# A change to a kernel

A Trainium2 kernel in Tile for eight cores. Each change is traced through the code before it is run; then its result is given, and at the end why.

## The inputs

From the reference program:

~~~python
kernel_name = 'mk_adj_preln_d2_adj_r2_505a44'
~~~

The reference program's inputs, by name, type and shape, before any split over the cores:

~~~text
x: bfloat16 [4096, 256]
adj: bfloat16 [4096, 4096]
L0_gnn_weight: bfloat16 [256, 256]
L0_gnn_bias: bfloat16 [256]
L0_gnn_node_w: bfloat16 [256, 1]
L0_gnn_edge_w: bfloat16 [256, 256]
L1_gnn_W: bfloat16 [256, 256]
~~~

## The kernel

This version passes the check below.

~~~python
import concourse.bass as bass
from concourse.libnrt import PhysicalAddress, get_dma_mask_from_physical, logical_to_physical_core_id
from concourse import mybir
BF = mybir.dt.bfloat16
F = mybir.dt.float32
ACT = mybir.ActivationFunctionType
OP = mybir.AluOpType
AX = mybir.AxisListType
NEG_BIG = -9000000000000000.0
EPS = 1e-10
CLIP = 1.0 - 1e-07
G8 = [list(range(8))]
def input_shard_spec():
    c = ("core_a", "core_b", "hbm")
    return {"x": (c, None), "adj": (c, None)}
class Order:
    def __init__(self, t0, engines):
        self.free = {e: t0 for e in engines}
        self.ev = {}
        self.ch = []
        self.n = 0
        self.now = t0
        self.log = []
    def add(self, gen, prio=0, at=0.0):
        self.ch.append([gen, prio, at, None, self.n])
        self.n += 1
    def done(self, key, extra=0.0):
        self.ev[key] = self.now + extra
    def dma(self, cost, key=None, extra=0.0, lag=0.0):
        self.free["M"] = max(self.free["M"], self.now + lag) + cost
        if key:
            self.ev[key] = self.free["M"] + extra
    def step(self, c, arg=None):
        try:
            c[3] = c[0].send(arg)
            if c[3][0] != "w" and isinstance(c[3][0], str):
                c[3] = (c[3],)
        except StopIteration:
            c[3] = None
            return False
        return True
    def run(self):
        live = []
        while live or self.ch:
            for c in self.ch:
                self.now = c[2]
                if self.step(c):
                    live.append(c)
            self.ch = []
            best = None
            for c in live:
                ok = True
                while ok and c[3][0] == "w" and c[3][1] in self.ev:
                    self.now = c[2] = max(c[2], self.ev[c[3][1]])
                    ok = self.step(c)
                if not ok or c[3][0] == "w":
                    continue
                for o in c[3]:
                    st = max(c[2], self.free[o[0]])
                    q = (st, c[1], st + o[1], c[4], c, o)
                    if len(c[3]) > 1 and o is not c[3][0] and st + o[1] >= first:
                        continue
                    if o is c[3][0]:
                        first = st + o[1]
                        mine = q
                    else:
                        mine = q
                st = mine[0]
                if best is None or st < best[0] - SLACK or (st < best[0] + SLACK and (c[1], st, c[4]) < (best[1], best[0], best[3])):
                    best = mine
            live = [c for c in live if c[3] is not None]
            if not live and not self.ch:
                break
            if best is None:
                assert self.ch, [c[3] for c in live]
                continue
            st, _, end, _, c, o = best
            self.free[o[0]] = end
            self.log.append((st, o[1], o[0], c[0].__name__))
            self.now = c[2] = end + o[2]
            if not self.step(c, o[0]):
                live.remove(c)
SLACK = 0.05
PRIO = {
    "mask0.0": 4.62, "score0.0": 49.47, "turn0.0": 27.95, "mask0.1": -17.66, "score0.1": 37.13, "turn0.1": -56.84,
    "mask0.2": 10.7, "score0.2": 33.3, "turn0.2": 11.98, "mask0.3": 20.44, "score0.3": 32.78, "turn0.3": -14.91,
    "expo0": -26.01, "attend0": 27.14, "chain0": 16.75, "scales0": -72.54, "mask1.0": 30.33, "score1.0": -11.82,
    "turn1.0": 168.56, "mask1.1": 7.38, "score1.1": 12.86, "turn1.1": 166.91, "mask1.2": 21.33, "score1.2": 16.33,
    "turn1.2": 110.33, "mask1.3": -9.23, "score1.3": 24.36, "turn1.3": 101.3, "expo1": -52.1, "attend1": 53.48,
    "chain1": -64.37, "scales1": 25.88, "mask2.0": 22.34, "score2.0": 81.77, "turn2.0": 46.65, "mask2.1": 21.63,
    "score2.1": 62.32, "turn2.1": 72.47, "mask2.2": 75.57, "score2.2": 26.55, "turn2.2": 73.59, "mask2.3": 58.36,
    "score2.3": 22.88, "turn2.3": 110.19, "expo2": -51.44, "attend2": 0.6, "chain2": 55.04, "scales2": -77.81,
    "mask3.0": -15.09, "score3.0": 58.77, "turn3.0": 101.8, "mask3.1": -24.21, "score3.1": 34.5, "turn3.1": 121.87,
    "mask3.2": -66.07, "score3.2": -2.65, "turn3.2": 188.07, "mask3.3": -119.21, "score3.3": 44.09, "turn3.3": 149.69,
    "expo3": 35.44, "attend3": 129.25, "chain3": -28.52, "scales3": -9.49, "resid": 33.01, "nodes": 14.74,
    "agg": 74.24,
}
FUSED = [(2, 3), (2, 2), (3, 1), (3, 0), (2, 0)]
SEQ = ["T2", "T3", "T0", "T1"]
def kernel(tc, ins, outs):
    nc = tc.nc
    v, s, g, pe = nc.vector, nc.scalar, nc.gpsimd, nc.tensor
    x, adj = ins["x"], ins["adj"]
    out = outs[0]
    s.preload_act_table_set("natural_log_exp_and_others")
    with tc.sbuf_pool(name="sb", bufs=1) as sb, tc.sbuf_pool(name="ov", bufs=1) as ov, tc.sbuf_pool(name="wk", bufs=2) as wk, \
            tc.psum_pool(name="pse", bufs=2) as pse, tc.psum_pool(name="pst", bufs=2) as pst, \
            tc.psum_pool(name="pso", bufs=1) as pso, tc.psum_pool(name="psm", bufs=1) as psm, \
            tc.manual_schedule(engines={mybir.EngineType.Pool, mybir.EngineType.SP, mybir.EngineType.PE, mybir.EngineType.DVE, mybir.EngineType.Activation}):
        xs = sb.tile([128, 4, 256], BF, name="xs")
        xv = x[:, :].rearrange("(t p) d -> p t d", p=128)
        nc.sync.dma_start(out=xs[:, 0:1, :], in_=xv[:, 0:1, :])
        nc.sync.dma_start(out=xs[:, 1:4, :], in_=xv[:, 1:4, :])
        ew = sb.tile([128, 2, 256], BF, name="ew")
        s.dma_start(out=ew[:], in_=ins["L0_gnn_edge_w"][:, :].rearrange("(k p) d -> p k d", p=128))
        adjn = [ov.tile([128, 8, 4, 128], BF, name=f"adjn{t}", offset=8192 * t) for t in range(4)]
        adjT = sb.tile([128, 32, 512], BF, name="adjT")
        def load_adj(t, lo, hi):
            nc.sync.dma_start(out=adjn[t][:, :, lo:hi, :], in_=adj[t * 128:(t + 1) * 128, :].rearrange("p (r t q) -> p r t q", r=8, t=4)[:, :, lo:hi, :])
        load_adj(0, 0, 2)
        wn = sb.tile([128, 2, 257], BF, name="wn")
        s.dma_start(out=wn[:, :, 0:256], in_=ins["L0_gnn_weight"][:, :].rearrange("(k p) d -> p k d", p=128))
        with nc.allow_non_contiguous_dma(reason="one column"):
            s.dma_start(out=wn[:, :, 256:257], in_=ins["L0_gnn_node_w"][:, :].rearrange("(k p) d -> p k d", p=128))
        load_adj(0, 2, 4)
        w1 = sb.tile([128, 2, 256], BF, name="w1")
        bias_b = sb.tile([128, 256], BF, name="bias_b")
        ident = sb.tile([128, 128], BF, name="ident")
        v.memset(ident[:], 0.0)
        g.affine_select(out=ident[:], in_=ident[:], pattern=[[-1, 128]], compare_op=OP.not_equal, fill=1.0, base=0, channel_multiplier=1)
        identf = sb.tile([128, 128], F, name="identf")
        onesf = sb.tile([128, 128], F, name="onesf")
        v.memset(onesf[:], 1.0)
        epsl = sb.tile([128, 1], F, name="epsl")
        v.memset(epsl[:], 1e-5)
        nln2 = sb.tile([128, 1], F, name="nln2")
        v.memset(nln2[:], -LN2)
        big = sb.tile([128, 1], F, name="big")
        v.memset(big[:], -NEG_BIG)
        pln2 = sb.tile([128, 1], F, name="pln2")
        v.memset(pln2[:], LN2)
        g.tensor_copy(identf[:], ident[:])
        xb = sb.tile([128, 4, 256], F, name="xb")
        x1 = xb
        h = ov.tile([128, 4, 256], BF, name="h", offset=24576)
        hT = ov.tile([128, 2, 4, 128], BF, name="hT", offset=26624)
        HT = sb.tile([128, 4, 2, 128], BF, name="HT")
        HTa = sb.tile([128, 8, 4, 2, 128], BF, name="HTa")
        S = sb.tile([128, 4, 256], BF, name="S")
        Sa = sb.tile([128, 8, 4, 256], BF, name="Sa")
        lg = sb.tile([128, 4], F, name="lg")
        lga = sb.tile([128, 8, 4], F, name="lga")
        Y = sb.tile([128, 4, 259], BF, name="Y")
        Ya = ov.tile([128, 8, 4, 260], BF, name="Ya", offset=0)
        h2T = sb.tile([128, 2, 512], BF, name="h2T")
        v.memset(Y[:, :, 258:259], 1.0)
        natt = sb.tile([128, 4], F, name="natt")
        scr = sb.tile([128, 2], BF, name="scr")
        ob = sb.tile([128, 4, 256], BF, name="ob")
        oa = HTa[:].rearrange("p r t k q -> p r t (k q)")
        od = Order(9.4, "PDAGMS")
        od.free["M"] = 14.8
        for key, at in {"x0": 10.9, "x1": 11.6, "x2": 11.6, "x3": 11.6, "adj0a": 15.3, "adj0b": 16.9, "ew": 12.3, "wn": 15.0}.items():
            od.ev[key] = at
        bias, em, mx, nm, sm, P, PT, sc, ops, mps, h2s, hps = {}, {}, {}, {}, {}, {}, {}, {}, {}, {}, {}, {}
        def W(key):
            return ("w", key)
        def start(t):
            yield W(f"x{t}")
            st = wk.tile([128, 6], F, name="st", bufs=4)
            mv = wk.tile([128, 2], F, name="mv", bufs=4)
            rl = wk.tile([128, 1], F, name="rl_a", bufs=4)
            rr = wk.tile([128, 1], F, name="rr_a", bufs=4)
            xc = wk.tile([128, 256], BF, name="xc", bufs=4)
            yield ("D", .34, .1)
            v.bn_stats(out=st[:], in_=xs[:, t, :])
            yield ("D", .07, .1)
            v.bn_aggr(out=mv[:], in_=st[:])
            yield ("A", .19, .1)
            s.activation(out=rl[:], in_=mv[:, 1:2], func=ACT.Ln, bias=epsl[:])
            yield ("D", .20, .1)
            v.tensor_scalar(out=xc[:], in0=xs[:, t, :], scalar1=mv[:, 0:1], scalar2=0.0, op0=OP.subtract, op1=OP.max)
            yield ("A", .09, .2)
            s.activation(out=rr[:], in_=rl[:], func=ACT.Exp, scale=-0.5)
            yield ("D", .20, .2)
            v.tensor_scalar(out=h[:, t, :], in0=xc[:], scalar1=rr[:], scalar2=None, op0=OP.mult)
            if t >= 2:
                yield W(f"hTe{t - 2}")
            yield ("P", .21, .2)
            tp = pst.tile([128, 8, 128], BF, name="pt")
            for k in range(2):
                pe.transpose(tp[:, k, :], h[:, t, k * 128:(k + 1) * 128], ident[:])
            yield ("D", .20, .2)
            v.tensor_copy(hT[:, :, t, :], tp[:, 0:2, :])
            od.done(f"hTe{t}")
            yield W("ew")
            if t >= 2:
                yield W(f"HT{t - 2}")
            yield ("P", .43, .2)
            hp = pse.tile([128, 2, 512], F, name="e")
            for m in range(2):
                for k in range(2):
                    pe.matmul(hp[:, m, 0:128], lhsT=ew[:, k, m * 128:(m + 1) * 128], rhs=hT[:, k, t, :], start=(k == 0), stop=(k == 1))
            yield ("A", .26, .2)
            s.copy(HT[:, t, :, :], hp[:, :, 0:128])
            od.done(f"HT{t}")
        def sup(t2):
            yield W("wn")
            yield W(f"hTe{2 * t2 + 1}")
            if t2:
                yield W("S0")
            for j in range(2):
                yield ("P", .22, .2)
                if j == 0:
                    sp = pso.tile([128, 512], F, name="o")
                    lp = psm.tile([128, 512], F, name="m")
                for k in range(2):
                    pe.matmul(sp[:, j * 256:(j + 1) * 256], lhsT=hT[:, k, 2 * t2 + j, :], rhs=wn[:, k, 0:256], start=(k == 0), stop=(k == 1))
                yield ("P", .1, .2)
                for k in range(2):
                    pe.matmul(lp[:, j:j + 1], lhsT=hT[:, k, 2 * t2 + j, :], rhs=wn[:, k, 256:257], start=(k == 0), stop=(k == 1))
            yield ("A", .48, .2)
            s.copy(S[:, 2 * t2:2 * t2 + 2, :], sp[:].rearrange("p (j d) -> p j d", j=2))
            yield ("D", .07, .2)
            v.tensor_copy(lg[:, 2 * t2:2 * t2 + 2], lp[:, 0:2])
            od.done(f"S{t2}")
        cc0 = tc.collective(replica_groups=G8, shared_outs=[HTa[:], Sa[:], lga[:]], sems=7)
        c0 = cc0.__enter__()
        def gate(dst, src):
            g.tensor_copy(dst, src)
        def sends():
            for t in range(4):
                yield W(f"HT{t}")
                yield ("G", .05, .2)
                n = c0.remote_dma_broadcast_einops(HTa[:, :, t, :, :].rearrange("p r k q -> p r (k q)"), HT[:, t, :, :].rearrange("p k q -> p (k q)"),
                                                   remote_sem=c0.sems[t], repeat="R p f -> S p R f")
                c0.wait_inc(c0.sems[t], n, acquire=[HTa[:, :, t, :, :]])
                od.dma(1.46, f"HTa{t}", .6, .2)
            for t, lo in ((1, 0), (1, 2), (2, 0), (2, 2)):
                yield ("G", .1, 0)
                gate(adjn[t][:, 0, lo, 0:2], HT[:, 3, 0, 0:2])
                load_adj(t, lo, lo + 2)
                od.dma(1.6, f"adj{t}{'ab'[lo // 2]}", 1.2, 1.0)
            yield W("S1")
            yield ("G", 1.2, 0)
            gate(scr[:], S[:, 3, 0:2])
            for _ in range(8):
                gate(scr[:], scr[:])
            for t in range(2):
                yield ("G", .05, .2)
                n = c0.remote_dma_broadcast_einops(Sa[:, :, 2 * t:2 * t + 2, :].rearrange("p r t d -> p r (t d)"), S[:, 2 * t:2 * t + 2, :].rearrange("p t d -> p (t d)"),
                                                   remote_sem=c0.sems[4 + t], repeat="R p f -> S p R f")
                c0.wait_inc(c0.sems[4 + t], n, acquire=[Sa[:, :, 2 * t:2 * t + 2, :]])
                od.dma(2.92, f"Sa{t}", .6, .2)
            yield ("G", .05, .2)
            n = c0.remote_dma_broadcast_einops(lga[:], lg[:], remote_sem=c0.sems[6], repeat="R p f -> S p R f")
            c0.wait_inc(c0.sems[6], n, acquire=[lga[:]])
            od.dma(.05, "lga", .6, .2)
            od.done("sent")
            cc0.__exit__(None, None, None)
        def loads():
            yield W("sent")
            yield ("G", .2, 0)
            gate(bias_b[:, 0:2], S[:, 3, 0:2])
            gate(w1[:, 0, 0:2], S[:, 3, 0:2])
            nc.sync.dma_start(out=bias_b[:], in_=ins["L0_gnn_bias"][:].rearrange("(o d) -> o d", o=1).to_broadcast([128, 256]))
            nc.sync.dma_start(out=w1[:], in_=ins["L1_gnn_W"][:, :].rearrange("(k p) d -> p k d", p=128))
            od.dma(.6, "bias_b", 1.2, 1.0)
            yield ("G", .1, 0)
            gate(adjn[3][:, 0, 0, 0:2], S[:, 3, 0:2])
            load_adj(3, 0, 4)
            od.dma(3.2, "adj3a", 1.2)
            od.done("adj3b", od.free["M"] + 1.2 - od.now)
            for k in SEQ:
                if k[0] == "T":
                    n = int(k[1])
                    yield ("S", .4, 0)
                    nc.sync.dma_start_transpose(out=adjT[:, :, n * 128:(n + 1) * 128], in_=adj[n * 128:(n + 1) * 128, :])
                    od.dma(3.85, f"adjT{n}", 1.4, .6)
                else:
                    t, hf = int(k[1]), int(k[3])
                    q = 4 * t + 2 * hf
                    yield W(f"wg{t}.{2 * hf}")
                    yield W(f"wg{t}.{2 * hf + 1}")
                    if q:
                        yield W(f"fl{(q - 1) // 4}.{(q - 1) % 4}")
                    if q >= 8:
                        n = q // 2 - 4
                        yield W(f"pv{n // 2}.{(n % 2) * 2 + 1}")
                    yield ("S", .4, 0)
                    PT[t, hf] = wk.tile([128, 16, 128], BF, name="PT", bufs=4)
                    nc.sync.dma_start_transpose(out=PT[t, hf][:], in_=P[t, hf][:].rearrange("p a b -> p (a b)"))
                    od.done(f"fl{t}.{2 * hf}", -.2)
                    od.done(f"fl{t}.{2 * hf + 1}", -.2)
                    od.dma(2.0, f"pt{t}.{2 * hf}", 1.4, .6)
                    od.done(f"pt{t}.{2 * hf + 1}", od.free["M"] + 1.4 - od.now)
            for n in range(4):
                yield W(f"adjT{n}")
            od.done("adjT")
        MASK = (("D", .34, .1), ("A", 1.04, .2))
        def mask(t, c):
            if t == 0:
                yield W("hTe3")
            if t >= 2:
                yield W(f"ttr{t - 2}.3")
            if c:
                yield W(f"mk{t}")
            yield W(f"adj{t}{'ab'[c // 2]}")
            e = yield MASK
            if c == 0:
                bias[t] = wk.tile([128, 4, 8, 128], BF, name="bias")
                od.done(f"mk{t}", -9)
            if e == "D":
                v.tensor_scalar(out=bias[t][:, c, :, :], in0=adjn[t][:, :, c, :], scalar1=0.0, scalar2=-NEG_BIG, op0=OP.is_le, op1=OP.mult)
            else:
                s.activation(out=bias[t][:, c, :, :], in_=adjn[t][:, :, c, :], func=ACT.Relu, scale=-1e30, bias=big[:])
            od.done(f"mask{t}.{c}")
        def resid():
            yield W("bias_b")
            for t in range(4):
                yield ("G", .62, 0)
                g.tensor_tensor(out=xb[:, t, :], in0=xs[:, t, :], in1=bias_b[:], op=OP.add)
                od.done(f"xb{t}")
        def nodes():
            yield W("S1")
            yield W("lga")
            lm = sb.tile([128, 1], F, name="lm")
            yield ("D", .1, .2)
            v.tensor_reduce(out=lm[:], in_=lga[:].rearrange("p r t -> p (r t)"), op=OP.max, axis=AX.X)
            yield ("P", .1, .2)
            mp = psm.tile([128, 512], F, name="m")
            pe.transpose(mp[0:1, 0:128], lm[:], identf[:])
            yield ("D", .15, .2)
            lm1 = sb.tile([1, 1], F, name="lm1")
            v.tensor_reduce(out=lm1[:], in_=mp[0:1, 0:128], op=OP.max, axis=AX.X, negate=True)
            yield ("P", .1, .2)
            mp2 = psm.tile([128, 512], F, name="m")
            pe.matmul(mp2[:, 0:1], lhsT=onesf[0:1, :], rhs=lm1[:], start=True, stop=True)
            yield ("D", .07, .2)
            nlm = sb.tile([128, 1], F, name="nlm")
            v.tensor_copy(nlm[:], mp2[:, 0:1])
            le = sb.tile([128, 32], F, name="le")
            les = sb.tile([128, 1], F, name="les")
            yield ("A", .2, .1)
            s.activation(out=le[:], in_=lga[:].rearrange("p r t -> p (r t)"), func=ACT.Exp, bias=nlm[:], accum_out=les[:])
            yield ("A", .1, .2)
            s.activation(out=natt[:], in_=lg[:], func=ACT.Exp, bias=nlm[:])
            yield ("P", .1, .2)
            mp3 = psm.tile([128, 512], F, name="m")
            pe.matmul(mp3[:, 0:1], lhsT=onesf[:], rhs=les[:], start=True, stop=True)
            yield ("D", .07, .1)
            rls = sb.tile([128, 1], F, name="rls")
            v.reciprocal(rls[:], mp3[:, 0:1])
            od.done("y-1")
            yield ("D", .07, .1)
            v.tensor_scalar(out=natt[:], in0=natt[:], scalar1=rls[:], scalar2=None, op0=OP.mult)
            od.done("natt")
        def score(t, c):
            q = 4 * t + c
            yield W(f"HTa{c}")
            yield W(f"HT{t}")
            if q < 2:
                yield W(f"HT{q + 2}")
            if q > 0:
                yield W(f"sc{q - 1}!")
            if q >= 2:
                yield W(f"ttr{(q - 2) // 4}.{(q - 2) % 4}")
            if q % 2 == 0 and q >= 6:
                yield W(f"ex{(q // 2 - 3) // 2}.{(q // 2 - 3) % 2}")
            yield ("P", 1.05, .2)
            od.done(f"sc{q}!")
            if c == 0:
                mx[t] = wk.tile([128, 4], F, name="mx")
            if c % 2 == 0:
                em[t, c // 2] = wk.tile([128, 2, 1024], F, name="em", bufs=3)
            ep = pse.tile([128, 2, 512], F, name="e")
            for k in range(2):
                for hf in range(2):
                    pe.matmul(ep[:, hf, :], lhsT=HT[:, t, k, :], rhs=HTa[:, hf * 4:(hf + 1) * 4, c, k, :], start=(k == 0), stop=(k == 1))
            yield W(f"mask{t}.{c}")
            yield ("D", 1.14, .1)
            v.tensor_tensor_reduce(out=em[t, c // 2][:, c % 2, :], in0=ep[:].rearrange("p a b -> p (a b)"), in1=bias[t][:, c, :, :].rearrange("p a b -> p (a b)"),
                                   scale=1.0, scalar=-3e38, op0=OP.subtract, op1=OP.max, accum_out=mx[t][:, c:c + 1])
            od.done(f"ttr{t}.{c}")
            if c == 3:
                nm[t] = wk.tile([128, 1], F, name="nm")
                yield ("D", .07, .2)
                v.tensor_reduce(out=nm[t][:], in_=mx[t][:], op=OP.max, axis=AX.X, negate=True)
                od.done(f"nm{t}")
        def expo(t):
            yield W(f"nm{t}")
            if t:
                yield W(f"ex{t - 1}.1")
            if t > 1:
                yield W(f"sc{t - 2}")
                yield W(f"o{t - 2}")
            sm[t] = wk.tile([128, 2], F, name="sm")
            for hf in range(2):
                n = 2 * t + hf - 4
                if n >= 0:
                    yield W(f"fl{n // 2}.{(n % 2) * 2 + 1}")
                yield ("A", 1.85, .2)
                P[t, hf] = wk.tile([128, 2, 1024], BF, name="P", bufs=4)
                s.activation(out=P[t, hf][:], in_=em[t, hf][:], func=ACT.Exp, bias=nm[t][:], accum_out=sm[t][:, hf:hf + 1])
                od.done(f"ex{t}.{hf}")
            yield W("natt")
            yield ("D", .07, .1)
            sc[t] = wk.tile([128, 1], F, name="sc")
            v.tensor_tensor(out=sc[t][:], in0=sm[t][:, 0:1], in1=sm[t][:, 1:2], op=OP.add)
            yield ("D", .07, .1)
            v.reciprocal(sc[t][:], sc[t][:])
            yield ("D", .07, .1)
            v.tensor_tensor(out=sc[t][:], in0=sc[t][:], in1=natt[:, t:t + 1], op=OP.mult)
            od.done(f"sc{t}")
        WEIGH = (("D", .6, .2), ("G", 2.05, .2))
        EVAC = (("A", .95, .2), ("D", .62, .2))
        banks = [q for q in range(16) if f"f{q // 4}.{q % 4 // 2}" not in SEQ]
        def turn(t, c):
            q = 4 * t + c
            yield W(f"ex{t}.{c // 2}")
            p = P[t, c // 2][:, c % 2, :].rearrange("p (r q) -> p r q", q=128)
            if (t, c) not in FUSED or f"f{t}.{c // 2}" in SEQ:
                e = yield WEIGH
                (v if e == "D" else g).tensor_tensor(out=p, in0=p, in1=adjn[t][:, :, c, :], op=OP.mult)
                od.done(f"wg{t}.{c}")
            if f"f{t}.{c // 2}" in SEQ:
                return
            b = banks.index(q)
            if b >= 2:
                yield W(f"pt{banks[b - 2] // 4}.{banks[b - 2] % 4}")
            if q % 2 == 0 and q >= 8:
                n = q // 2 - 4
                yield W(f"pv{n // 2}.{(n % 2) * 2 + 1}")
            if q:
                yield W(f"fl{(q - 1) // 4}.{(q - 1) % 4}")
            yield ("P", .55, .2)
            if c % 2 == 0:
                PT[t, c // 2] = wk.tile([128, 16, 128], BF, name="PT", bufs=4)
            tp = pst.tile([128, 8, 128], BF, name="pt")
            for r in range(8):
                pe.transpose(tp[:, r, :], P[t, c // 2][:, c % 2, r * 128:(r + 1) * 128], ident[:])
            od.done(f"fl{t}.{c}", -.2)
            dst = PT[t, c // 2][:, (c % 2) * 8:(c % 2 + 1) * 8, :]
            if (t, c) not in FUSED:
                e = yield EVAC
                (s.copy if e == "A" else v.tensor_copy)(dst, tp[:])
            else:
                yield W(f"adjT{t}")
                yield ("D", .6, .2)
                v.tensor_tensor(out=dst, in0=tp[:], in1=adjT[:].rearrange("p (r t) i -> p t r i", t=4)[:, c, :, t * 128:(t + 1) * 128], op=OP.mult)
            od.done(f"pt{t}.{c}")
        def attend(t):
            if t > 0:
                yield W(f"o{t - 1}")
            for c in range(4):
                yield W(f"pt{t}.{c}")
                yield W(f"Sa{c // 2}")
                yield ("P", 1.06, .0)
                if c == 0:
                    ops[t] = pso.tile([128, 512], F, name="o")
                for r in range(8):
                    pe.matmul(ops[t][:, 0:256], lhsT=PT[t, c // 2][:, (c % 2) * 8 + r, :], rhs=Sa[:, r, c, :], start=(c == 0 and r == 0), stop=(c == 3 and r == 7))
                od.done(f"pv{t}.{c}", .2)
        D1, A1 = ("D", .07, .13), ("A", .1, .2)
        def chain(t):
            yield W(f"pv{t}.3")
            yield W(f"sc{t}")
            yield W(f"xb{t}")
            if t > 1:
                yield W(f"Y{t - 2}")
            yield ("D", .4, .13)
            v.scalar_tensor_tensor(out=x1[:, t, :], in0=ops[t][:, 0:256], scalar=sc[t][:], in1=xb[:, t, :], op0=OP.mult, op1=OP.add)
            od.done(f"o{t}")
            st = wk.tile([128, 6], F, name="st", bufs=4)
            mv2 = wk.tile([128, 2], F, name="mv", bufs=4)
            yield ("D", .34, .13)
            v.bn_stats(out=st[:], in_=x1[:, t, :])
            yield ("D", .07, .13)
            v.bn_aggr(out=mv2[:], in_=st[:])
            od.done(f"mv{t}")
            xc = h2s[t] = wk.tile([128, 256], BF, name="xc2")
            r2 = wk.tile([128, 2], F, name="r2")
            ga = wk.tile([128, 1], F, name="ga")
            od.add(scales(t, xc, mv2, r2, ga), PRIO.get(f"scales{t}", 3), od.now)
            yield ("D", .2, .2)
            v.tensor_scalar(out=xc[:], in0=x1[:, t, :], scalar1=mv2[:, 0:1], scalar2=0.0, op0=OP.subtract, op1=OP.max)
            od.done(f"xc{t}")
            yield W(f"y{t - 1}")
            yield ("P", .13, .2)
            mp = mps[t] = psm.tile([128, 512], F, name="m")
            tp = mp[:, 256:512].bitcast(BF).rearrange("p (k q) -> p k q", q=128)
            for k in range(2):
                pe.transpose(tp[:, k, :], xc[:, k * 128:(k + 1) * 128], ident[:])
            e = yield (("D", .2, .2), ("A", .35, .2))
            (v.tensor_copy if e == "D" else s.copy)(h2T[:, :, t * 128:(t + 1) * 128], tp[:, 0:2, :])
            yield ("P", .27, .2)
            for k in range(2):
                pe.matmul(mp[:, 0:256], lhsT=h2T[:, k, t * 128:(t + 1) * 128], rhs=w1[:, k, :], start=(k == 0), stop=(k == 1))
            m2 = wk.tile([128, 1], F, name="m2")
            junk2 = wk.tile([128, 256], F, name="junk2")
            yield ("A", .37, .2)
            s.activation(out=junk2[:], in_=mp[:, 0:256], func=ACT.Square, accum_out=m2[:])
            yield W(f"r2{t}")
            yield ("D", .1, .2)
            v.tensor_scalar(out=m2[:], in0=m2[:], scalar1=r2[:, 0:1], scalar2=EPS * EPS, op0=OP.mult, op1=OP.max)
            l3 = wk.tile([128, 1], F, name="l3")
            yield A1
            s.activation(out=l3[:], in_=m2[:], func=ACT.Ln, scale=4.0)
            mn = wk.tile([128, 1], F, name="mn")
            yield ("A", .19, .2)
            s.activation(out=mn[:], in_=l3[:], func=ACT.Exp, scale=0.5, bias=nln2[:])
            nz = wk.tile([128, 1], F, name="nz")
            rz = wk.tile([128, 1], F, name="rz")
            od.add(zeros(t, mn, l3, r2, nz, rz), PRIO.get(f"scales{t}", 3), od.now)
            yield W(f"ga{t}")
            E = wk.tile([128, 2], F, name="E")
            yield ("A", .19, .2)
            s.activation(out=E[:, 0:1], in_=mn[:], func=ACT.Exp, scale=ga[:])
            yield W(f"rz{t}")
            yield D1
            v.reciprocal(E[:, 1:2], E[:, 0:1])
            cf = wk.tile([128, 1], F, name="cf")
            yield ("D", .19, 0)
            v.tensor_scalar(out=cf[:], in0=E[:, 0:1], scalar1=E[:, 1:2], scalar2=rz[:], op0=OP.subtract, op1=OP.mult)
            ch = wk.tile([128, 1], F, name="ch")
            yield ("D", .13, .0)
            v.tensor_scalar(out=ch[:], in0=E[:, 0:1], scalar1=E[:, 1:2], scalar2=-2.0, op0=OP.add, op1=OP.add)
            yield ("D", .39, .0)
            v.tensor_scalar(out=Y[:, t, 0:256], in0=mp[:, 0:256], scalar1=cf[:], scalar2=None, op0=OP.mult)
            od.done(f"y{t}")
            gm = wk.tile([128, 1], F, name="gm")
            yield ("D", .13, .13)
            v.tensor_scalar(out=gm[:], in0=ch[:], scalar1=nz[:], scalar2=1.0, op0=OP.mult, op1=OP.add)
            yield D1
            v.tensor_scalar(out=Y[:, t, 256:257], in0=gm[:], scalar1=1e-15 - 1.0, scalar2=None, op0=OP.max)
            yield ("D", .07, .2)
            v.tensor_tensor(out=Y[:, t, 257:258], in0=gm[:], in1=Y[:, t, 256:257], op=OP.subtract)
            od.done(f"Y{t}")
        def scales(t, xc, mv2, r2, ga):
            rl = wk.tile([128, 1], F, name="rl_b")
            yield ("A", .1, .0)
            s.activation(out=rl[:], in_=mv2[:, 1:2], func=ACT.Ln, bias=epsl[:])
            yield W(f"xc{t}")
            junk = wk.tile([128, 256], F, name="junk")
            n2 = wk.tile([128, 1], F, name="n2")
            yield ("A", .4, .0)
            s.activation(out=junk[:], in_=xc[:], func=ACT.Square, accum_out=n2[:])
            yield ("A", .1, .2)
            s.activation(out=r2[:, 0:1], in_=rl[:], func=ACT.Exp, scale=-1.0)
            od.done(f"r2{t}")
            yield ("D", .1, .2)
            v.tensor_scalar(out=n2[:], in0=n2[:], scalar1=r2[:, 0:1], scalar2=EPS * EPS, op0=OP.mult, op1=OP.max)
            l2 = wk.tile([128, 1], F, name="l2")
            yield A1
            s.activation(out=l2[:], in_=n2[:], func=ACT.Ln, scale=4.0)
            nn = wk.tile([128, 2], F, name="nn")
            yield ("A", .19, .1)
            s.activation(out=nn[:, 0:1], in_=l2[:], func=ACT.Exp, scale=0.5, bias=nln2[:])
            yield ("A", .19, .0)
            s.activation(out=nn[:, 1:2], in_=l2[:], func=ACT.Exp, scale=-0.5, bias=pln2[:])
            pm = wk.tile([128, 2], F, name="pm")
            yield D1
            v.tensor_scalar(out=pm[:, 1:2], in0=nn[:, 0:1], scalar1=CLIP, scalar2=1.0, op0=OP.min, op1=OP.add)
            yield ("A", .1, .0)
            s.activation(out=r2[:, 1:2], in_=rl[:], func=ACT.Exp, scale=-0.5)
            yield ("D", .07, .2)
            v.tensor_scalar(out=pm[:, 0:1], in0=pm[:, 1:2], scalar1=-1.0, scalar2=2.0, op0=OP.mult, op1=OP.add)
            lpm = wk.tile([128, 2], F, name="lpm")
            yield A1
            s.activation(out=lpm[:], in_=pm[:], func=ACT.Ln)
            yield ("D", .19, .2)
            v.tensor_scalar(out=ga[:], in0=lpm[:, 1:2], scalar1=lpm[:, 0:1], scalar2=nn[:, 1:2], op0=OP.subtract, op1=OP.mult)
            od.done(f"ga{t}")
        def zeros(t, mn, l3, r2, nz, rz):
            rm = wk.tile([128, 1], F, name="rm")
            yield ("A", .19, .2)
            s.activation(out=rm[:], in_=l3[:], func=ACT.Exp, scale=-0.5, bias=pln2[:])
            yield ("D", .07, .1)
            v.tensor_scalar(out=nz[:], in0=mn[:], scalar1=EPS, scalar2=0.5, op0=OP.is_gt, op1=OP.mult)
            yield ("D", .19, .13)
            v.tensor_scalar(out=rz[:], in0=rm[:], scalar1=nz[:], scalar2=r2[:, 1:2], op0=OP.mult, op1=OP.mult)
            od.done(f"rz{t}")
        acc = {}
        od_prio = {0: 91, 3: 92}
        def share():
            yield W("adjT")
            yield W("mask2.0")
            yield W("mask2.1")
            yield W("mask2.2")
            yield W("mask2.3")
            yield W("pt0.3")
            yield W("Y0")
            ycc = tc.collective(replica_groups=G8, shared_outs=[Ya[:]], sems=4)
            cc = ycc.__enter__()
            for t in range(4):
                yield W(f"Y{t}")
                yield ("G", .05, .5)
                n = cc.remote_dma_broadcast_einops(Ya[:, :, t, 0:259], Y[:, t, :], remote_sem=cc.sems[t], repeat="R p f -> S p R f")
                cc.wait_inc(cc.sems[t], n, acquire=[Ya[:, :, t, :]])
                if t == 3:
                    ycc.__exit__(None, None, None)
                    od.done("shared")
                od.dma(1.5, f"Ya{t}", .5, .2)
        def agg(i, t):
            yield W(f"Ya{t}")
            yield W(f"ag{i}.{t - 1}" if t else (f"ag{i - 1}.0" if i else "Ya0"))
            if t == 0:
                yield W(f"ttr3.{2 + i}" if i < 2 else f"pt{banks[i - 4] // 4}.{banks[i - 4] % 4}")
            yield ("P", 1.07, .0)
            if t == 0:
                if i < 2:
                    a = pse.tile([128, 2, 512], F, name="e")[:, 0, :]
                else:
                    a = pst.tile([128, 8, 128], BF, name="pt")[:].rearrange("p a b -> p (a b)").bitcast(F)
                acc[i] = a
            for r in range(8):
                pe.matmul(acc[i][:, 0:259], lhsT=adjT[:, r * 4 + t, i * 128:(i + 1) * 128], rhs=Ya[:, r, t, 0:259], start=(t == 0 and r == 0), stop=(t == 3 and r == 7))
            od.done(f"ag{i}.{t}")
            if t == 3:
                od.done(f"acc{i}", .2)
        def epilogue(lo, n):
            tiles = {}
            def sm(tag, w=1):
                if tag not in tiles:
                    tiles[tag] = wk.tile([128, w, n], F, name=f"{tag}_{lo}", bufs=1)
                return tiles[tag]
            def mul(o, a, b):
                v.tensor_tensor(out=o, in0=a, in1=b, op=OP.mult)
            d3 = wk.tile([128, n, 3], F, name=f"d3_{lo}", bufs=1)
            q, d, d2, rd, sq = sm("q", 2), sm("d"), sm("d2"), sm("rd"), sm("sq", 2)
            R = wk.tile([128, n, 256], F, name=f"R_{lo}", bufs=1)
            junk = wk.tile([128, 256], F, name=f"junk_{lo}", bufs=1)
            for i in range(n):
                yield W(f"acc{lo + i}")
                yield ("D", .07, .0)
                v.tensor_copy(d3[:, i, :], acc[lo + i][:, 256:259])
                yield ("A", .37, .1)
                s.activation(out=junk[:], in_=acc[lo + i][:, 0:256], func=ACT.Square, accum_out=q[:, 0, i:i + 1])
            qe = od.now + .1
            od.now -= .3
            yield D1
            v.tensor_tensor(out=d[:, 0, :], in0=d3[:, :, 0], in1=d3[:, :, 1], op=OP.add)
            od.add(signs(lo, n, sm, d3, R, q, junk), od_prio[lo] + .1, od.now)
            yield D1
            mul(d2[:], d[:], d[:])
            yield D1
            v.tensor_scalar(out=d2[:], in0=d2[:], scalar1=EPS * EPS, scalar2=None, op0=OP.max)
            yield D1
            v.reciprocal(rd[:], d2[:])
            od.ev[f"q{lo}"] = qe
            yield W(f"q{lo}")
            yield D1
            mul(sq[:, 0:1, :], q[:, 0:1, :], rd[:])
            yield ("D", .07, .0)
            v.tensor_scalar(out=sq[:, 1:2, :], in0=sq[:, 0:1, :], scalar1=-1.0, scalar2=1.0, op0=OP.mult, op1=OP.add)
            yield D1
            v.tensor_scalar(out=sq[:, 0:1, :], in0=sq[:, 0:1, :], scalar1=4 * EPS * EPS, scalar2=None, op0=OP.max)
            yield ("D", .07, .2)
            v.tensor_scalar(out=sq[:, 1:2, :], in0=sq[:, 1:2, :], scalar1=EPS, scalar2=None, op0=OP.max)
            lq, r2, a, lpm, z, c = sm("lq", 2), sm("r2", 2), sm("a", 2), sm("lpm", 2), sm("z"), sm("c")
            yield A1
            s.activation(out=lq[:], in_=sq[:], func=ACT.Ln, scale=4.0)
            od.add(inverse(lo, n, sm), od_prio[lo] + .1, od.now)
            yield ("A", .19, .2)
            s.activation(out=r2[:], in_=lq[:], func=ACT.Exp, scale=0.5, bias=nln2[:])
            yield ("D", .07, .0)
            v.scalar_tensor_tensor(out=a[:, 1:2, :], in0=r2[:, 1:2, :], scalar=1.0, in1=r2[:, 0:1, :], op0=OP.add, op1=OP.subtract)
            yield D1
            v.scalar_tensor_tensor(out=a[:, 0:1, :], in0=r2[:, 1:2, :], scalar=1.0, in1=r2[:, 0:1, :], op0=OP.add, op1=OP.add)
            yield ("D", .07, .2)
            v.tensor_scalar(out=a[:, 1:2, :], in0=a[:, 1:2, :], scalar1=1e-9, scalar2=None, op0=OP.max)
            yield A1
            s.activation(out=lpm[:], in_=a[:], func=ACT.Ln)
            yield D1
            v.tensor_tensor(out=z[:], in0=lpm[:, 0:1, :], in1=lpm[:, 1:2, :], op=OP.subtract)
            yield W(f"sg{lo}")
            yield D1
            v.scalar_tensor_tensor(out=z[:], in0=z[:], scalar=2 * ATCLIP, in1=sm("ab")[:], op0=OP.min, op1=OP.mult)
            yield W(f"g1{lo}")
            yield D1
            v.scalar_tensor_tensor(out=c[:], in0=z[:], scalar=2 * ATCLIP, in1=sm("g1")[:], op0=OP.min, op1=OP.mult)
            yield W(f"sr{lo}")
            un, e2, ru, ep = sm("un"), sm("e2"), sm("ru"), sm("ep")
            yield D1
            mul(un[:], c[:], sm("sr")[:])
            yield ("D", .07, .2)
            v.tensor_scalar(out=un[:], in0=un[:], scalar1=EPS, scalar2=None, op0=OP.max)
            yield A1
            s.activation(out=e2[:], in_=un[:], func=ACT.Exp, scale=2.0)
            od.now -= .3
            yield D1
            v.reciprocal(ru[:], un[:])
            yield D1
            mul(c[:], c[:], ru[:])
            yield D1
            v.tensor_scalar(out=ep[:], in0=e2[:], scalar1=1.0, scalar2=None, op0=OP.add)
            yield D1
            v.scalar_tensor_tensor(out=c[:], in0=e2[:], scalar=-1.0, in1=c[:], op0=OP.add, op1=OP.mult)
            yield D1
            v.reciprocal(ep[:], ep[:])
            yield D1
            mul(c[:], c[:], ep[:])
            for i in range(n):
                yield ("D", .4, .2)
                v.scalar_tensor_tensor(out=ob[:, lo + i, :], in0=R[:, i, :], scalar=c[:, 0, i:i + 1], in1=x1[:, lo + i, :], op0=OP.mult, op1=OP.add)
                od.done(f"ob{lo + i}")
        def inverse(lo, n, sm):
            ld, g1 = sm("ld"), sm("g1")
            yield A1
            s.activation(out=ld[:], in_=sm("d2")[:], func=ACT.Ln, scale=4.0)
            yield ("D", .07, .2)
            v.tensor_tensor(out=ld[:], in0=ld[:], in1=sm("lq")[:, 0:1, :], op=OP.add)
            yield ("A", .19, .2)
            s.activation(out=g1[:], in_=ld[:], func=ACT.Exp, scale=-0.5, bias=pln2[:])
            od.done(f"g1{lo}")
        def signs(lo, n, sm, d3, R, q, junk):
            sg, ab, qr, sr = sm("sg"), sm("ab"), sm("qr"), sm("sr")
            yield D1
            v.tensor_tensor(out=sg[:, 0, :], in0=d3[:, :, 2], in1=sm("d")[:, 0, :], op=OP.mult)
            yield D1
            v.tensor_scalar(out=sg[:], in0=sg[:], scalar1=0.0, scalar2=2.0, op0=OP.is_ge, op1=OP.mult)
            yield ("D", .07, .2)
            v.tensor_scalar(out=sg[:], in0=sg[:], scalar1=-1.0, scalar2=None, op0=OP.add)
            yield ("D", .07, .1)
            v.scalar_tensor_tensor(out=ab[:, 0, :], in0=d3[:, :, 2], scalar=-1.0, in1=d3[:, :, 2], op0=OP.mult, op1=OP.max)
            od.done(f"sg{lo}")
            for i in range(n):
                yield ("A", .37, 0)
                s.activation(out=R[:, i, :], in_=acc[lo + i][:, 0:256], func=ACT.Relu, scale=sg[:, 0, i:i + 1])
            for i in range(n):
                yield ("A", .4, .1)
                s.activation(out=junk[:], in_=R[:, i, :], func=ACT.Square, accum_out=q[:, 1, i:i + 1])
            yield ("D", .07, .2)
            v.tensor_scalar(out=qr[:], in0=q[:, 1:2, :], scalar1=EPS * EPS, scalar2=None, op0=OP.max)
            yield A1
            s.activation(out=qr[:], in_=qr[:], func=ACT.Ln, scale=4.0)
            yield ("A", .19, .2)
            s.activation(out=sr[:], in_=qr[:], func=ACT.Exp, scale=0.5, bias=nln2[:])
            od.done(f"sr{lo}")
        def finish():
            yield W("shared")
            yield W("ob0")
            with tc.collective(replica_groups=G8, shared_outs=[HTa[:]], sems=4) as cc:
                for k in range(4):
                    yield W(f"ob{k}")
                    yield ("G", .3, .1)
                    for arm in tc.SwitchCoreId([mybir.EngineType.Pool, mybir.EngineType.SP], n=256):
                        rank = arm.logical % 8
                        dst = logical_to_physical_core_id(arm.logical - rank, arm.node_id_4, trn_type="TRN2")
                        pa = PhysicalAddress.from_phys(dst, node_id=arm.node_id_4)
                        cc.remote_dma(oa[:, rank, k, :], ob[:, k, :], remote_sem=cc.sems[k], pid=pa.pnc, routing_id=pa.rid,
                                      dma_engine_mask=get_dma_mask_from_physical(int(arm) % 128, dst))
                        if rank == 0:
                            cores = [logical_to_physical_core_id(arm.logical + r, arm.node_id_4, trn_type="TRN2") for r in range(8)]
                            cc.wait_inc(cc.sems[k], sum(bin(get_dma_mask_from_physical(c, dst)).count("1") for c in cores), acquire=[HTa[:, :, k, :, :]])
                            nc.sync.dma_start(out=out[:, :].rearrange("(r t p) d -> t p r d", r=8, t=4)[k], in_=oa[:, :, k, :])
        def warm(n, key):
            if key:
                yield W(key)
            mp = psm.tile([128, 512], F, name="m")
            for _ in range(n):
                yield ("P", .11, 0)
                pe.matmul(mp[:, 0:128], lhsT=ident[:], rhs=ident[:], start=True, stop=True)
        def add(gen, name, default):
            od.add(gen, PRIO.get(name, default))
        od.add(warm(30, None), -1)
        for t in range(4):
            od.add(start(t), t)
        for t in range(2):
            od.add(sup(t), 4)
        od.add(sends(), 0)
        od.add(loads(), 5)
        add(resid(), "resid", 6)
        add(nodes(), "nodes", 7)
        for t in range(4):
            for c in range(4):
                add(mask(t, c), f"mask{t}.{c}", 10 + 10 * t if t else 4.5)
                add(score(t, c), f"score{t}.{c}", 10 + 10 * t + c)
                add(turn(t, c), f"turn{t}.{c}", 24 + 10 * t + c)
            add(expo(t), f"expo{t}", 15 + 10 * t)
            add(attend(t), f"attend{t}", 28 + 10 * t)
            add(chain(t), f"chain{t}", 5)
        od.add(share(), 0)
        for i in range(4):
            for t in range(4):
                add(agg(i, t), f"agg{i}.{t}", 90 + (i + t if i < 3 else 6 + t) / 10)
        od.add(epilogue(0, 3), 91)
        od.add(epilogue(3, 1), 92)
        od.add(finish(), 93)
        od.run()
ATCLIP = 8.317766166719343
LN2 = 0.6931471805599453
~~~

## The check

Each version is built for the chip and then run in the instruction-level simulator with its race detector on. The run must end, and the outputs must be finite and agree with the reference within bounds. A version can fail by a data race, a semaphore race, a deadlock, NaN or inf, wrong values, a read of memory that it has not written, or a refusal by the build. The simulator fills memory that was never written with NaN and refuses most reads of bytes that still belong to an earlier tile. Tile gives a tile its slot at its first write; tiles of one tag take their slots in the order in which the code first writes them, while other ready work may be reordered; a deadlock over slots is found when the kernel is built. The race detector takes semaphore waits and drains, with what follows from them, as order. Queue order serves between TensorE's matmuls and transposes, except in the row-tile case below; on another engine it does not order a compute instruction's write after an earlier compute instruction's read, whatever the distance. It also counts as data races, when nothing orders them, two engines on one PSUM bank and 32-partition quadrant, reads included; two matmuls from different row tiles of one tiling mode into one bank and quadrant; and two Pool instructions in which different Q7 cores both read or both write the same 16 partitions, the cores being counted from each operand's start partition. A wait on an engine's compute instruction covers its earlier compute instructions. Most reads of SBUF or PSUM bytes last written under another tensor's name are refused, padding included.

## Change 1, to the kernel above

~~~diff
--- before.py
+++ after.py
@@ -80,23 +80,25 @@
             self.now = c[2] = end + o[2]
             if not self.step(c, o[0]):
                 live.remove(c)
-SLACK = 0.05
+SLACK = 0.1
 PRIO = {
-    "mask0.0": 4.62, "score0.0": 49.47, "turn0.0": 27.95, "mask0.1": -17.66, "score0.1": 37.13, "turn0.1": -56.84,
-    "mask0.2": 10.7, "score0.2": 33.3, "turn0.2": 11.98, "mask0.3": 20.44, "score0.3": 32.78, "turn0.3": -14.91,
-    "expo0": -26.01, "attend0": 27.14, "chain0": 16.75, "scales0": -72.54, "mask1.0": 30.33, "score1.0": -11.82,
-    "turn1.0": 168.56, "mask1.1": 7.38, "score1.1": 12.86, "turn1.1": 166.91, "mask1.2": 21.33, "score1.2": 16.33,
-    "turn1.2": 110.33, "mask1.3": -9.23, "score1.3": 24.36, "turn1.3": 101.3, "expo1": -52.1, "attend1": 53.48,
-    "chain1": -64.37, "scales1": 25.88, "mask2.0": 22.34, "score2.0": 81.77, "turn2.0": 46.65, "mask2.1": 21.63,
-    "score2.1": 62.32, "turn2.1": 72.47, "mask2.2": 75.57, "score2.2": 26.55, "turn2.2": 73.59, "mask2.3": 58.36,
-    "score2.3": 22.88, "turn2.3": 110.19, "expo2": -51.44, "attend2": 0.6, "chain2": 55.04, "scales2": -77.81,
-    "mask3.0": -15.09, "score3.0": 58.77, "turn3.0": 101.8, "mask3.1": -24.21, "score3.1": 34.5, "turn3.1": 121.87,
-    "mask3.2": -66.07, "score3.2": -2.65, "turn3.2": 188.07, "mask3.3": -119.21, "score3.3": 44.09, "turn3.3": 149.69,
-    "expo3": 35.44, "attend3": 129.25, "chain3": -28.52, "scales3": -9.49, "resid": 33.01, "nodes": 14.74,
-    "agg": 74.24,
+    "mask0.0": 36.63, "score0.0": -94.25, "turn0.0": 100.13, "agg0.0": 151.38, "mask0.1": 126.02, "score0.1": 35.96,
+    "turn0.1": -38.47, "agg0.1": 211.07, "mask0.2": 95.08, "score0.2": 56.63, "turn0.2": 82.91, "agg0.2": 163.12,
+    "mask0.3": 113.69, "score0.3": 15.68, "turn0.3": 90.98, "agg0.3": 119.73, "expo0": -30.9, "attend0": 77.07,
+    "chain0": -35.41, "scales0": -197.7, "mask1.0": 16.46, "score1.0": -150.63, "turn1.0": 117.0, "agg1.0": 132.34,
+    "mask1.1": 66.54, "score1.1": -87.74, "turn1.1": 66.23, "agg1.1": 93.86, "mask1.2": 30.19, "score1.2": -65.85,
+    "turn1.2": 59.93, "agg1.2": 221.7, "mask1.3": 44.47, "score1.3": -60.5, "turn1.3": 15.34, "agg1.3": 61.96,
+    "expo1": -54.36, "attend1": -2.06, "chain1": -85.07, "scales1": 95.19, "mask2.0": -151.8, "score2.0": -65.82,
+    "turn2.0": -121.99, "agg2.0": 85.6, "mask2.1": -59.82, "score2.1": -115.06, "turn2.1": -2.01, "agg2.1": 136.88,
+    "mask2.2": -66.92, "score2.2": -177.89, "turn2.2": -9.2, "agg2.2": 196.52, "mask2.3": -5.73, "score2.3": -180.71,
+    "turn2.3": -70.94, "agg2.3": 160.07, "expo2": -66.52, "attend2": -4.06, "chain2": 134.38, "scales2": -78.78,
+    "mask3.0": -48.69, "score3.0": 50.04, "turn3.0": 170.88, "agg3.0": 266.96, "mask3.1": -3.94, "score3.1": 91.88,
+    "turn3.1": 177.57, "agg3.1": 303.83, "mask3.2": -124.1, "score3.2": 55.2, "turn3.2": 212.01, "agg3.2": 258.07,
+    "mask3.3": -58.27, "score3.3": 73.44, "turn3.3": 146.4, "agg3.3": 282.45, "expo3": 92.12, "attend3": 141.65,
+    "chain3": -16.69, "scales3": -30.1, "resid": 56.77, "nodes": 39.18,
 }
-FUSED = [(2, 3), (2, 2), (3, 1), (3, 0), (2, 0)]
-SEQ = ["T2", "T3", "T0", "T1"]
+FUSED = [(1, 3), (2, 3), (3, 1), (3, 3)]
+SEQ = ["T3", "T2", "f1.1", "f2.1", "T0", "T1"]
 def kernel(tc, ins, outs):
     nc = tc.nc
     v, s, g, pe = nc.vector, nc.scalar, nc.gpsimd, nc.tensor
~~~

### Trace

1. The diff, hunk by hunk.
- `SLACK = 0.05` becomes `0.1`. It alters which ready generator `Order.run` emits next, and touches no buffer by itself.
- `PRIO` is replaced. The keys `agg0.0` to `agg3.3` are new; `add(agg(i, t), f"agg{i}.{t}", ...)` now finds them, where the old `"agg"` key matched nothing.
- `FUSED` goes from (2,3),(2,2),(3,1),(3,0),(2,0) to (1,3),(2,3),(3,1),(3,3). It touches the weighing reads of `adjn`, the evacuations of tag `pt`, and the reads of `adjT`.
- `SEQ` becomes T3, T2, f1.1, f2.1, T0, T1. Two SBUF-to-SBUF DMA transposes now fill `PT[1,1]` and `PT[2,1]`, and `banks` shrinks.

2. Names and counts. `banks` drops q with key f1.1 (q = 6, 7) and f2.1 (q = 10, 11), leaving [0,1,2,3,4,5,8,9,12,13,14,15], 12 entries. For (1,3) and (2,3), `or f"f{t}.{c // 2}" in SEQ` makes them weigh and then return, so their FUSED entries are inert. `banks.index(q)` is never reached for q = 6, 7, 10, 11. No ValueError.

3. Waits of f1.1. `t, hf = int(k[1]), int(k[3])` gives 1, 1 and q = 6. It waits on wg1.2, wg1.3 and `fl{5//4}.{5%4}` = fl1.1. It posts fl1.2, fl1.3, pt1.2 and pt1.3. Turn (2,0), q = 8, waits on `fl1.3`, which now comes from `loads`, and on `pt{banks[4]}` = pt1.0. `attend(1)` gets pt1.2 and pt1.3. All keys have a producer.

4. Waits of f2.1. q = 10: wg2.2, wg2.3, fl2.1, and n = 1 gives pv0.3. It posts fl2.2, fl2.3 and the pt keys. Turn (3,0) waits on fl2.3. Does anything needed by f2.1 wait on T0 or T1? The only live fused turns are (3,1) and (3,3), which wait on `adjT3`, the first SEQ entry. `adjT` as a whole is needed by `share` only. No cycle among keys.

5. Layout of the new transposes. `P[t,hf]` is [128, 2, 1024] bf16, viewed as [128, 2048]; `PT` is [128, 16, 128]. Block b holds columns 128b to 128b+127, so block (c%2)*8+r is rank r of chunk c. `attend` reads `PT[...][:, (c % 2) * 8 + r, :]`, the same index the TensorE path writes. The dtype is 2-byte, the destination is SBUF, the partition count is a multiple of 16, and the queue is SP: the Trainium skill's page on DMA asks for these of a transpose. All transposes here are on the one SP stream, so the two-stream corruption named there does not arise.

6. Is the weighting complete before the transpose? Both wg keys are posted after `tensor_tensor(out=p, in0=p, in1=adjn...)` is emitted, and the DMA reads the same tile `P[t,hf]`. Tile sees writer and reader by name, so the semaphore follows.

7. `Ya` over `adjn`. `Ya` takes 8*4*260*2 = 16640 bytes from offset 0: all of `adjn0` and `adjn1`, plus 256 bytes of `adjn2`, which are exactly r = 0, c = 0. Formerly (2,0) was fused and did not weigh with `adjn2`. Now it reads `adjn[2][:, :, 0, :]`, bytes under `Ya`. Can `share` write `Ya` before that read is emitted? `share` waits on mask2.* and on `adjT`, not on wg2.0. But `adjT` is posted after T1, which follows f2.1 in the same generator; f2.1 waited on fl2.1, which follows fl2.0 by the fl chain, and fl2.0 is posted after wg2.0 in `turn(2,0)`. wg2.2 and wg2.3 are direct waits, wg2.1 precedes fl2.1, and fl1.3 covers every `adjn1` read. The new SEQ order closes this.

8. Slots of `PT` (4 buffers). PT[2,1] needs PT[0,1] released: pv0.3, waited on. PT[3,0] (q = 12, n = 2) waits on pv1.1, and PT[3,1] on pv1.3. Can a DMA be emitted before the sibling's first write, since f1.1 waits on fl1.1 and not on pt1.0? f1.1 also needs wg1.2 and wg1.3, both after ex1.1, while turn (1,0) needs ex1.0, its own weighing, the transposes of earlier banks and pt0.2. Its evacuation may use A or D. The normal order holds by model time, though no key enforces it. For PT[2,1] a swap is harmless, as pv0.3 was already waited on.

9. Slots of `P` (4 buffers). P[3,0] waits on fl1.1, P[3,1] on fl1.3, now posted after the f1.1 transpose is emitted. The DMA's read is an earlier accessor, so the new write is behind the release.

10. PSUM tag `pt` (2 buffers). Turn q = 8 has b = 6 and waits on pt1.0; q = 12 has b = 8 and waits on pt2.0; q = 15 has b = 11 and waits on pt3.1. agg2 and agg3 use `banks[-2]` = 14 and `banks[-1]` = 15, so pt3.2 and pt3.3. Could agg2.0 be emitted before the transposes of turn (3,3)? Those need ex3.1, fl3.2 and pt3.1. agg2.0 needs Ya0, and thus all of T0 and T1 after f2.1, about 10 µs of modelled DMA. Turn (3,3) does not weigh, so it should be well ahead.

11. PSUM tag `e`. agg0 waits on ttr3.2, agg1 on ttr3.3. Score (3,3) needs the sc chain and waits for ex through q = 14 (ex2.0). Ya0 is far later for the same reason as in step 10, so agg0 comes after score (3,3). With the new agg priorities the four accumulations may interleave differently, but they sit in four separate banks, and `ag{i}.{t-1}` keeps each group's start first.

12. Reordered masks. mask2.0 has priority -151.8 against mask1.0 at 16.46. mask2.0 needs ttr0.3 and adj2a, and the adj1 loads precede adj2 by 3.2 µs in the model. Selection is by earliest start, priority mattering only within SLACK, so mask1.0 should go first. scales1 (95.19) against scales2 (-78.78) is similar: chain 2 starts only after attend 2, about 4 µs after o1.

13. Transposes beside remote writes. The last `cc0` send precedes SEQ by `W("sent")`, and `share` sends after `adjT`, so f1.1 and f2.1 lie between the sends in code order; Tile serialises transposes with remote sends besides.

14. Weighing the finds. Each changed read has a producer and a key. The riskiest new access is the read of `adjn[2][:, :, 0, :]` by turn (2,0) under `Ya`, closed by `yield W("adjT")` with f2.1 ahead of T1. What remains is a slot order that rests on modelled times (steps 8, 10, 12), which would show as a deadlock; nothing printed forces it. The forecast is a pass.

Verdict before the run: it passes the check (chance of passing: 82 in 100).

### Result

The version passed the check.

## Why change 1 passed

A near version read memory that it had not written, or went out of bounds:

~~~text
concourse.bass_interp.WorkerFailure: Worker process crashed during simulation: 1 (exit code 1), 2 (exit code 1), 3 (exit code 1), 4 (exit code 1), 5 (exit code 1), 6 (exit code 1), 7 (exit code 1), 8 (exit code 1)
Worker 1 raised RuntimeError: Attempt to read data for sbuf tensor mx_597 (id: 107) accessed memory that's potentially conflicting with
- mx_374 (line 375, id: 79)
(The other workers' errors are in this exception's `raised`, and on stderr.)
~~~

From that version to this one:

~~~diff
--- before.py
+++ after.py
@@ -83,21 +83,21 @@
 SLACK = 0.1
 PRIO = {
-    "mask0.0": 230.37, "score0.0": 297.92, "turn0.0": 249.62, "agg0.0": 272.17, "mask0.1": -12.58, "score0.1": 237.37,
-    "turn0.1": -24.09, "agg0.1": 285.16, "mask0.2": -47.58, "score0.2": 109.56, "turn0.2": 427.71, "agg0.2": 74.87,
-    "mask0.3": 74.41, "score0.3": 104.11, "turn0.3": 160.25, "agg0.3": 89.4, "expo0": 114.94, "attend0": -149.75,
-    "chain0": -63.08, "scales0": -282.77, "mask1.0": 68.62, "score1.0": 173.57, "turn1.0": 269.62, "agg1.0": 213.01,
-    "mask1.1": 86.29, "score1.1": -122.83, "turn1.1": 327.23, "agg1.1": 140.39, "mask1.2": -53.87, "score1.2": -26.46,
-    "turn1.2": 54.64, "agg1.2": 630.66, "mask1.3": 27.93, "score1.3": 62.36, "turn1.3": -12.97, "agg1.3": 338.78,
-    "expo1": -170.52, "attend1": -83.27, "chain1": 72.28, "scales1": -335.13, "mask2.0": 489.71, "score2.0": 194.61,
-    "turn2.0": 270.89, "agg2.0": 156.95, "mask2.1": 375.1, "score2.1": 239.95, "turn2.1": 344.46, "agg2.1": 240.52,
-    "mask2.2": 279.38, "score2.2": 221.74, "turn2.2": -10.11, "agg2.2": 223.85, "mask2.3": 706.29, "score2.3": 260.12,
-    "turn2.3": 229.7, "agg2.3": 427.84, "expo2": -91.92, "attend2": 304.47, "chain2": 88.55, "scales2": -168.47,
-    "mask3.0": 36.09, "score3.0": -113.95, "turn3.0": 282.59, "agg3.0": -87.21, "mask3.1": 332.25, "score3.1": 228.47,
-    "turn3.1": 151.99, "agg3.1": -189.94, "mask3.2": 283.27, "score3.2": 106.05, "turn3.2": 458.7, "agg3.2": -92.82,
-    "mask3.3": 153.91, "score3.3": -260.93, "turn3.3": 192.76, "agg3.3": -163.68, "expo3": 73.55, "attend3": 118.63,
-    "chain3": -249.48, "scales3": -183.28, "resid": 149.86, "nodes": -108.42,
+    "mask0.0": 36.63, "score0.0": -94.25, "turn0.0": 100.13, "agg0.0": 151.38, "mask0.1": 126.02, "score0.1": 35.96,
+    "turn0.1": -38.47, "agg0.1": 211.07, "mask0.2": 95.08, "score0.2": 56.63, "turn0.2": 82.91, "agg0.2": 163.12,
+    "mask0.3": 113.69, "score0.3": 15.68, "turn0.3": 90.98, "agg0.3": 119.73, "expo0": -30.9, "attend0": 77.07,
+    "chain0": -35.41, "scales0": -197.7, "mask1.0": 16.46, "score1.0": -150.63, "turn1.0": 117.0, "agg1.0": 132.34,
+    "mask1.1": 66.54, "score1.1": -87.74, "turn1.1": 66.23, "agg1.1": 93.86, "mask1.2": 30.19, "score1.2": -65.85,
+    "turn1.2": 59.93, "agg1.2": 221.7, "mask1.3": 44.47, "score1.3": -60.5, "turn1.3": 15.34, "agg1.3": 61.96,
+    "expo1": -54.36, "attend1": -2.06, "chain1": -85.07, "scales1": 95.19, "mask2.0": -151.8, "score2.0": -65.82,
+    "turn2.0": -121.99, "agg2.0": 85.6, "mask2.1": -59.82, "score2.1": -115.06, "turn2.1": -2.01, "agg2.1": 136.88,
+    "mask2.2": -66.92, "score2.2": -177.89, "turn2.2": -9.2, "agg2.2": 196.52, "mask2.3": -5.73, "score2.3": -180.71,
+    "turn2.3": -70.94, "agg2.3": 160.07, "expo2": -66.52, "attend2": -4.06, "chain2": 134.38, "scales2": -78.78,
+    "mask3.0": -48.69, "score3.0": 50.04, "turn3.0": 170.88, "agg3.0": 266.96, "mask3.1": -3.94, "score3.1": 91.88,
+    "turn3.1": 177.57, "agg3.1": 303.83, "mask3.2": -124.1, "score3.2": 55.2, "turn3.2": 212.01, "agg3.2": 258.07,
+    "mask3.3": -58.27, "score3.3": 73.44, "turn3.3": 146.4, "agg3.3": 282.45, "expo3": 92.12, "attend3": 141.65,
+    "chain3": -16.69, "scales3": -30.1, "resid": 56.77, "nodes": 39.18,
 }
-FUSED = [(1, 0), (1, 1), (2, 3), (3, 0), (3, 2), (3, 3)]
-SEQ = ["f1.0", "T2", "T3", "f2.0", "T0", "T1"]
+FUSED = [(1, 3), (2, 3), (3, 1), (3, 3)]
+SEQ = ["T3", "T2", "f1.1", "f2.1", "T0", "T1"]
 def kernel(tc, ins, outs):
     nc = tc.nc
~~~

The near version broke in the order in which `score` emits its row-max writes. Each `tensor_tensor_reduce` fills one column of `mx[t]`; the step with `c == 3` then emits `v.tensor_reduce(out=nm[t][:], in_=mx[t][:], ...)`. `score(t, 3)` waits only for `ttr` of two steps earlier, so columns 0 and 1 are covered and column 3 is its own. No key covers column 2: `mask{t}.{c}`, the modelled start times and `PRIO` decide it.

Tile derives dependencies from the emitted order. For row tiles 2 and 3, a reduce emitted before column 2's write reads bytes last written by an earlier `mx` tile, since the tag has two slots. The message reports this, `mx_597` against `mx_374`; the rule comes from the message and the check's text.

The near version gave "score3.3" -260.93 against "score3.2" 106.05, and "mask3.3" 153.91 against "mask3.2" 283.27, so row tile 3 is the likely place. The message names neither t nor the column. This version has 55.2 before 73.44 and -124.1 before -58.27. Its "score2.3" (-180.71) and "score0.3" (15.68) still rank before their "2.2" and "0.2" steps (-177.89, 56.63); the pass shows that column 2 was still written before the reduce there. `FUSED` and `SEQ` also differ, and their separate effect is not run.

On a chip. No chip run of this version is shown, and a pass in the simulator leaves that open.

The trace in hindsight. The forecast was right. Step 14 is false where it says that what remains is a slot order which would show as a deadlock: the column order in `mx` remained too, and it shows as a refused read. Step 7's clause that fl1.3 covers every `adjn1` read does not hold by keys for mask1.2, since nm1 does not wait on ttr1.2; `score(2, 0)` waits on ttr1.2 and f2.1 follows it, so the conclusion on `Ya` stands. Steps 2 and 7 recount correctly: 12 entries in `banks`, 16640 bytes for `Ya`, 256 of them in `adjn2`. Step 7 settled the new `adjn[2]` read. The trace never examined `mx`, the place where the near version broke, so its pass rests on an incomplete list of order risks. Step 12 compared priorities across row tiles for `bias` but not "score2.3" with "score2.2" within one tile. Steps 8, 10 and 12 rested on modelled times rather than waits; the pass settles those doubts for this emission order only.

To carry over. When priorities that set emission order change, check for each reduction over a tile filled in columns by several generators that every column's write is emitted first; here `score(t, 3)` has a wait for columns 0 and 1 but none for column 2.
